# A change to a kernel

A Trainium2 kernel in raw Bass. Each change is traced through the code before it is run; then its result is given, and at the end why.

## The inputs

From the reference program:

~~~python
kernel_name = 'mk_sandwich_d4_jaxref_r4_fef1c5'
~~~

The reference program's inputs, by name, type and shape:

~~~text
L0_attn_x: float32 [8, 512, 256]
L0_attn_norm1_w: float32 [256]
L0_attn_norm2_w: float32 [256]
L0_attn_conv_w: float32 [256, 4]
L0_attn_conv_b: float32 [256]
L0_attn_wq: float32 [256, 256]
L0_attn_wk: float32 [256, 256]
L0_attn_wv: float32 [256, 256]
L0_attn_wb: float32 [256, 16]
L0_attn_wa: float32 [256, 16]
L0_attn_wo: float32 [256, 256]
L0_attn_wg: float32 [256, 691]
L0_attn_wu: float32 [256, 691]
L0_attn_wd: float32 [691, 256]
L0_ffn_router_w: float32 [256, 16]
L0_ffn_wg_r: float32 [16, 256, 64]
L0_ffn_wu_r: float32 [16, 256, 64]
L0_ffn_wd_r: float32 [16, 64, 256]
L0_ffn_wg_s: float32 [2, 256, 128]
L0_ffn_wu_s: float32 [2, 256, 128]
L0_ffn_wd_s: float32 [2, 128, 256]
L1_attn_fw_in_w: float32 [1024, 256]
L1_attn_fw_conv_w: float32 [512, 1, 4]
L1_attn_fw_conv_b: float32 [512]
L1_attn_fw_xproj_w: float32 [48, 512]
L1_attn_fw_dt_w: float32 [512, 16]
L1_attn_fw_dt_b: float32 [512]
L1_attn_fw_Alog: float32 [512, 16]
L1_attn_fw_Dp: float32 [512]
L1_attn_fw_out_w: float32 [256, 512]
L1_attn_bw_in_w: float32 [1024, 256]
L1_attn_bw_conv_w: float32 [512, 1, 4]
L1_attn_bw_conv_b: float32 [512]
L1_attn_bw_xproj_w: float32 [48, 512]
L1_attn_bw_dt_w: float32 [512, 16]
L1_attn_bw_dt_b: float32 [512]
L1_attn_bw_Alog: float32 [512, 16]
L1_attn_bw_Dp: float32 [512]
L1_attn_bw_out_w: float32 [256, 512]
L1_attn_proj_w: float32 [256, 512]
L1_attn_proj_b: float32 [256]
L1_attn_ln_w: float32 [256]
L1_attn_ln_b: float32 [256]
L1_ffn_router_w: float32 [8, 256]
L1_ffn_w1: float32 [8, 512, 256]
L1_ffn_w2: float32 [8, 256, 512]
L2_attn_W_hash: float32 [256, 16]
L2_attn_W_q: float32 [256, 256]
L2_attn_b_q: float32 [256]
L2_attn_W_v: float32 [256, 256]
L2_attn_b_v: float32 [256]
L2_attn_W_o: float32 [256, 256]
L2_attn_b_o: float32 [256]
L2_ffn_CB: float32 [256, 256]
L2_ffn_SCB: float32 [256]
L2_ffn_bias: float32 [256]
L3_attn_w_attn: float32 [256, 768]
L3_attn_w_proj: float32 [256, 256]
L3_attn_decay_raw: float32 [16]
L3_ffn_w_freq_real: float32 [256, 256]
L3_ffn_w_freq_imag: float32 [256, 256]
L3_ffn_bias: float32 [256]
~~~

## The kernel

This version passes the check below. Parts that the changes do not touch are left out, as marked.

~~~python
from contextlib import ExitStack
import numpy as np
import concourse.bass as bass
from concourse import mybir
F32 = mybir.dt.float32
BF16 = mybir.dt.bfloat16
I32 = mybir.dt.int32
U32 = mybir.dt.uint32
ALU = mybir.AluOpType
ACT = mybir.ActivationFunctionType
AX = mybir.AxisListType
P = 128
BATCH, SEQ, DIM = 8, 512, 256
# ... lines 14 to 18 left out
class Chain:
    def __init__(self, eng, sem):
        self.eng, self.sem, self.n = eng, sem, 0
    def mark(self, ins):
        self.n += 1
        return ins.then_inc(self.sem, 1)
# ... lines 25 to 27 left out
    def link(self, ins):
        self.mark(ins)
        self.wait()
    def restart(self):
        self.wait()
        self.eng.sem_clear(self.sem)
        self.n = 0
class Signals:
    def __init__(self, nc, ctx, layer):
        self.nc, self.ctx, self.layer, self.taken = nc, ctx, layer, []
    def __call__(self, name):
        self.taken.append(self.ctx.enter_context(self.nc.semaphore(f"{self.layer}_{name}")))
# ... lines 40 to 43 left out
    def clear(self):
        with self.nc.Block() as block:
            @block.sync
            def _(sp):
                for sem in self.taken:
# ... lines 49 to 52 left out
        sb = lambda name, shape, dt=F32: ctx.enter_context(nc.sbuf_tensor(name, shape, dt))
        self.X = sb("X", [P, NT, DIM])
        self.ident = sb("ident", [P, P])
# ... lines 56 to 59 left out
        self.tmp = sb("tmp", [P, TPB, DIM])
# ... lines 61 to 69 left out
    chain.mark(dve.scalar_tensor_tensor(out=y, in0=t, scalar=1.5, in1=y, op0=ALU.subtract, op1=ALU.mult))
# ... lines 71 to 78 left out
def norm_stage(dve, chain, core, tiles, stage, eps=LN_EPS):
# ... lines 80 to 82 left out
    elif stage == 1:
# ... lines 84 to 101 left out
        last = dve.tensor_scalar(xn[:, j, :], tiles[j], core.mv[:, j, 0:1], core.rs[:, 0, j:j + 1], ALU.subtract, ALU.mult)
# ... lines 103 to 106 left out
def back_stage(dve, chain, core, b, y, stage, y_read=None):
# ... lines 108 to 111 left out
    for j in range(TPB):
        last = dve.tensor_scalar(core.tmp[:, j, :], y[:, j, :], core.mv[:, j, 0:1], core.rs[:, 0, j:j + 1],
# ... lines 114 to 121 left out
    chain.mark(dve.tensor_tensor(xb, xb, core.tmp[:, :, :], ALU.add))
def back(dve, chain, core, b, y, y_read=None):
    for stage in range(NORM_STAGES):
        back_stage(dve, chain, core, b, y, stage, y_read)
def transposes(pe, core, xn, pt, sent):
    for j in range(TPB):
        for k in range(KC):
            last = pe.transpose(pt[:, k, j * P:(j + 1) * P], xn[:, j, k * P:(k + 1) * P], core.ident[:, :])
    last.then_inc(sent, 1)
def row_of(ap):
    return ap.rearrange("(a n) -> a n", a=1)
def prologue(core, ctx, x_dram):
    nc = core.nc
    core.first_loaded, core.x_loaded = (ctx.enter_context(nc.semaphore(n)) for n in ("first_loaded", "x_loaded"))
    blank = ctx.enter_context(nc.semaphore("ident_steps"))
    with nc.Block() as block:
        @block.sync
        def _(sp):
            for rows, tiles, done in ((slice(0, 1), slice(0, TPB), core.first_loaded), (slice(1, BATCH), slice(TPB, NT), core.x_loaded)):
                sp.dma_start(core.X[:, tiles, :], x_dram[rows].rearrange("b (j p) d -> p (b j) d", p=P)).then_inc(done, 16)
        @block.gpsimd
        def _(pool):
            pool.memset(core.ident[:, :], 0.0).then_inc(blank, 1)
            pool.wait_ge(blank, 1)
            pool.affine_select(out=core.ident[:, :], in_=core.ident[:, :], compare_op=ALU.not_equal, fill=1.0,
                               base=0, pattern=[[-1, P]], channel_multiplier=1).then_inc(blank, 1)
            pool.wait_ge(blank, 2)
            pool.tensor_copy(core.ident_bf[:, :], core.ident[:, :]).then_inc(blank, 1)
# ... lines 150 to 152 left out
def epilogue(core, out_dram, rows=range(BATCH)):
    nc = core.nc
    with nc.semaphore("x_stored") as x_stored, nc.Block() as block:
# ... lines 156 to 160 left out
def delta_project(core, qkv, gates, conv_w_dram, conv_b_dram, norm_w_dram, w_dram):
# ... lines 162 to 164 left out
    HEADS, HD = 16, 16
    QK = 2 * DIM
    with ExitStack() as ctx:
        sb = lambda n, shape, dt=F32: ctx.enter_context(nc.sbuf_tensor(f"{name}_{n}", shape, dt))
        ps = lambda n, shape: ctx.enter_context(nc.psum_tensor(f"{name}_{n}", shape, F32))
        sem = Signals(nc, ctx, name)
# ... lines 171 to 176 left out
        sq = sb("sq", [P, TPB, 2 * HD, HEADS])
        norm = sb("norm", [P, 5, TPB * QK // HD])
        x_scale = sb("x_scale", [P, 2, TPB])
        gate_bias = sb("gate_bias", [P, 2])
        pt = ps("pt", [P, KC, SEQ])
        pq = ps("pq", [P, 2, 2, SEQ])
# ... lines 183 to 185 left out
        chain_dve = sem("chain_dve")
# ... lines 187 to 215 left out
        def _(act):
            act.wait_ge(loaded, 16 * 4)
            act.wait_ge(consts, 2)
            def copy_input(b):
                act.wait_ge(turned, b + 1)
                wait_from(act, conv_ready, KC * b)
                for k in range(KC):
                    last = act.activation(xs[:, k, K - 1:], pt[:, k, :], ACT.Copy, scale=nw[:, k:k + 1])
                last.then_inc(xs_ready, 1)
            def row(b, last=False, more=True):
# ... lines 226 to 230 left out
                for j in range(TPB):
                    act.wait_ge(tile_ready, TPB * b + j + 1)
                    heads = bass.ds(HEADS * b, HEADS)
                    for c in range(3):
                        src = pq[:, j % 2, c // 2, c % 2 * DIM:c % 2 * DIM + DIM].rearrange("p (h e) -> p e h", e=HD)
                        act.activation(qkv[:, j, c * HD:(c + 1) * HD, heads], src, ACT.Copy).then_inc(qk_ready if c == 1 else tile_read, 1)
                    for c in range(2):
                        at = DIM + c * HEADS
                        done = act.activation(gates[:, j, c, heads], pq[:, j % 2, 1, at:at + HEADS], ACT.Sigmoid,
# ... lines 240 to 246 left out
        def _(pool):
# ... lines 248 to 250 left out
            def row(b):
                pool.wait_ge(qk_ready, TPB * (b + 1))
                wait_from(pool, qk_done, b)
                own = qkv[:, :, 0:2 * HD, bass.ds(HEADS * b, HEADS)]
                pool.tensor_tensor(sq[:, :, :, :], own, own, ALU.mult).then_inc(sq_ready, 1)
            row(0)
            with pool.Fori(1, BATCH) as b:
                row(b)
        @block.vector
        def _(dve):
            chain = Chain(dve, chain_dve)
# ... lines 262 to 287 left out
                        else:
                            chain.mark(ins)
                    if tap < K - 2:
                        chain.wait()
            def lengths(b):
                dve.wait_ge(sq_ready, b + 1)
                chain.link(dve.tensor_reduce(norm[:, 1, :].rearrange("p (g h) -> p g h", h=HEADS), sq[:, :, :, :].rearrange("p j (c e) h -> p (j c) h e", e=HD), AX.X, ALU.add))
                chain.link(dve.tensor_scalar(norm[:, 2, :], norm[:, 1, :], 1e-6, None, ALU.add))
                rsqrt(dve, chain, norm[:, 0, :], norm[:, 2, :], norm[:, 3, :], norm[:, 4, :])
                for c in range(2):
                    part = qkv[:, :, c * HD:(c + 1) * HD, bass.ds(HEADS * b, HEADS)]
                    scale = norm[:, 0, :].rearrange("p (j c h) -> p j c h", j=TPB, c=2)[:, :, c, :]
                    last = dve.tensor_tensor(part, part, scale.unsqueeze(2).broadcast_to([P, TPB, HD, HEADS]), ALU.mult)
                last.then_inc(qk_done, 1)
            def row(b, last=False, more=True):
                if not last:
                    convolve(b + 1)
                lengths(b)
                if more:
                    dve.wait_ge(turned, b + 2)
                    front_rms(b + 2)
                chain.restart()
            dve.wait_ge(core.first_loaded, 16)
            front_rms(0)
            dve.wait_ge(loaded, 16 * 4)
            convolve(0)
            dve.wait_ge(turned, 1)
            dve.wait_ge(core.x_loaded, 16)
            front_rms(1)
            chain.restart()
            rows_but_two(dve, row)
def rows_but_two(eng, row):
    row(0)
    with eng.Fori(1, BATCH - 2) as b:
        row(b)
    row(BATCH - 2, more=False)
    row(BATCH - 1, last=True, more=False)
def delta_recurrence(core, qkv, gates):
    nc = core.nc
# ... lines 327 to 438 stand in the diff
                    for i, half in enumerate(halves):
                        if t % G > 0:
# ... lines 441 to 448 stand in the diff
                        chain.mark(dve.tensor_reduce(d[:, t % 2, half], prod[:, now, half, :], AX.X, ALU.add))
                    for i, half in enumerate(halves):
                        after(3 + i)
                        chain.mark(dve.tensor_tensor(outer[:, half, :], d[:, t % 2, half].unsqueeze(2).broadcast_to([P, HALF, HD]),
                                                     key(0), ALU.mult))
# ... lines 454 to 465 stand in the diff
def delta_finish(core, o, wo_dram, norm_w_dram, wg_dram, wu_dram, wd_dram):
    nc = core.nc
    AT_OUTPUTS, AT_MIX, AT_NORMALISED = 0, 1, 4
    name = "fin"
    HEADS, HD = 16, 16
    I = wg_dram.shape[1]
    NB = -(-I // P)
    sizes = [min(P, I - P * m) for m in range(NB)]
    with ExitStack() as ctx:
        sb = lambda n, shape, dt=F32: ctx.enter_context(nc.sbuf_tensor(f"{name}_{n}", shape, dt))
        ps = lambda n, shape: ctx.enter_context(nc.psum_tensor(f"{name}_{n}", shape, F32))
        sem = Signals(nc, ctx, name)
        xn = sb("xn", [P, TPB, DIM])
        os = sb("os", [P, TPB, DIM])
        oT = sb("oT", [P, KC, SEQ])
        h, hn = sb("h", [P, 2, TPB, DIM]), sb("hn", [P, TPB, DIM])
        hnT = sb("hnT", [P, 2, KC, SEQ])
        y = sb("y", [P, TPB, DIM])
        act_g, mid = sb("act_g", [P, 2, SEQ]), sb("mid", [P, 2, SEQ])
        wo, wg, wu = sb("wo", [P, KC, DIM]), sb("wg", [P, KC, I]), sb("wu", [P, KC, I])
        wd, nw = sb("wd", [P, NB, DIM]), sb("nw", [P, KC])
        sq = sb("sq", [P, TPB])
        pt = ps("pt", [P, KC, SEQ])
        pgu = ps("pgu", [P, 2, 2, SEQ])
        py = ps("py", [P, TPB, DIM])
        loaded = sem("loaded")
        os_ready, o_sent, oT_ready, mix_ready, hn_ready, hn_sent, hnT_ready = (
            sem(n) for n in ("os_ready", "o_sent", "oT_ready", "mix_ready", "hn_ready", "hn_sent", "hnT_ready"))
        gu_ready, silu_ready, mid_ready, y_ready, y_read, chain_dve = (
            sem(n) for n in ("gu_ready", "silu_ready", "mid_ready", "y_ready", "y_read", "chain_dve"))
        block = sem.block()
        @block.sync
        def _(sp):
            sp.dma_start(wo[:, :, :], wo_dram.rearrange("(k p) n -> p k n", p=P)).then_inc(loaded, 16)
            sp.dma_start(wg[:, :, :], wg_dram.rearrange("(k p) n -> p k n", p=P)).then_inc(loaded, 16)
            sp.dma_start(wu[:, :, :], wu_dram.rearrange("(k p) n -> p k n", p=P)).then_inc(loaded, 16)
            for m in range(NB):
                sp.dma_start(wd[0:sizes[m], m, :], wd_dram[P * m:P * m + sizes[m], :]).then_inc(loaded, 16)
            with nc.allow_non_contiguous_dma(reason="a short vector"):
                sp.dma_start(nw[:, :], norm_w_dram.rearrange("(k p) -> p k", p=P)).then_inc(loaded, 16)
        LOADS = 16 * (4 + NB)
        @block.gpsimd
        def _(pool):
            def row(b):
                wait_from(pool, o_sent, b)
                pool.tensor_copy(os[:, :, :].rearrange("p j (h e) -> p j h e", e=HD),
                                 o[:, :, :, bass.ds(HEADS * b, HEADS)].rearrange("p j e h -> p j h e")).then_inc(os_ready, 1)
            row(0)
            with pool.Fori(1, BATCH) as b:
                row(b)
        @block.tensor
        def _(pe):
            def turn_outputs(b):
                pe.wait_ge(os_ready, b + 1)
                wait_from(pe, hnT_ready, b)
                transposes(pe, core, os, pt, o_sent)
# ... lines 522 to 566 left out
        def _(act):
            def copy_outputs(b):
                act.wait_ge(o_sent, b + 1)
                wait_from(act, mix_ready, b)
                act.activation(oT[:, :, :], pt[:, :, :], ACT.Copy).then_inc(oT_ready, 1)
            def copy_normalised(b, p):
                act.wait_ge(hn_sent, b + 1)
                wait_from(act, y_ready, b - 1)
                for k in range(KC):
                    last = act.activation(hnT[:, p, k, :], pt[:, k, :], ACT.Copy, scale=nw[:, k:k + 1])
# ... lines 577 to 591 left out
        def _(dve):
            chain = Chain(dve, chain_dve)
# ... lines 594 to 600 left out
            def normalise(b, p, part):
                own = h[:, p]
                rs = core.rs
                step = lambda stage: rsqrt_stage(dve, chain, rs[:, 0, :], rs[:, 1, :], rs[:, 2, :], rs[:, 3, :], stage)
                if part == 0:
                    dve.wait_ge(mix_ready, b + 1)
                    chain.link(dve.tensor_tensor(own[:, :, :], xn[:, :, :], pt[:, :, :].rearrange("p a (j n) -> p (a j) n", j=2), ALU.add))
                    for j in range(TPB):
                        chain.mark(dve.bn_stats(core.stats[:, j, :], own[:, j, :]))
                elif part == 1:
# ... lines 611 to 619 left out
                else:
# ... lines 621 to 623 left out
                    for j in range(TPB):
                        ins = dve.tensor_scalar(hn[:, j, :], own[:, j, :], rs[:, 0, j:j + 1], None, ALU.mult)
                    ins.then_inc(hn_ready, 1)
            def row(b, p, first=False, last=False, more=True):
# ... lines 628 to 641 left out
                chain.restart()
# ... lines 643 to 645 left out
            chain.restart()
            rows_in_pairs(dve, row)
def delta_layer(core, conv_w, conv_b, norm1_w, norm2_w, wqkvba, wo, wg, wu, wd):
    nc = core.nc
    with ExitStack() as ctx:
        qkv = ctx.enter_context(nc.sbuf_tensor("qkv", [P, TPB, 48, P], F32))
        gates = ctx.enter_context(nc.sbuf_tensor("gates", [P, TPB, 2, P], F32))
        delta_project(core, qkv, gates, conv_w, conv_b, norm1_w, wqkvba)
        delta_recurrence(core, qkv, gates)
        delta_finish(core, qkv[:, :, 0:16, :], wo, norm2_w, wg, wu, wd)
def wait_from(eng, sem, value):
    if not isinstance(value, int) or value > 0:
        eng.wait_ge(sem, value)
def fused_moe_layer(core, router_dram, wg_dram, wu_dram, wd_dram, spread_dram):
    nc = core.nc
    E = router_dram.shape[1]
    NB = wg_dram.shape[1] // P
    ROWS = spread_dram.shape[0]
    AT_TURN, AT_LOGITS, AT_WEIGHTS = 3, 5, 7
    name = "moe0"
    with ExitStack() as ctx:
        sb = lambda n, shape, dt=F32: ctx.enter_context(nc.sbuf_tensor(f"{name}_{n}", shape, dt))
        ps = lambda n, shape: ctx.enter_context(nc.psum_tensor(f"{name}_{n}", shape, F32))
        sem = Signals(nc, ctx, name)
# ... lines 670 to 674 left out
        spread = sb("spread", [ROWS, NB, P])
# ... lines 676 to 679 left out
        at = sb("at", [P, TPB, 8], U32)
# ... lines 681 to 687 left out
        pgu = ps("pgu", [P, 2, 2, SEQ])
        pr = ps("pr", [P, SEQ])
        spare = ps("spare", [P, SEQ])
        py = ps("py", [P, TPB, DIM])
# ... lines 692 to 696 left out
        y_ready, y_read, chain_dve = sem("y_ready"), sem("y_read"), sem("chain_dve")
        block = sem.block()
        @block.sync
        def _(sp):
            sp.dma_start(wr[:, :, :], router_dram.rearrange("(k p) n -> p k n", p=P)).then_inc(router_loaded, 16)
            sp.dma_start(spread[:, :, :], spread_dram).then_inc(loaded, 16)
# ... lines 703 to 706 left out
        def _(pool):
            pool.iota(number[:, :], pattern=[[1, E]], base=0, channel_multiplier=0,
# ... lines 709 to 713 left out
        def _(pe):
# ... lines 715 to 735 left out
            def row(b, p, first=False, last=False, more=True):
                def up(m):
# ... lines 738 to 746 left out
                    pe.matmul(pr[:, :], spread[:, m, :], combT[:, p, :], start=True, stop=True).then_inc(gu_ready, 1)
# ... lines 748 to 776 left out
        def _(act):
            def copy_input(b, p, k):
                act.wait_ge(turned, KC * b + k + 1)
                wait_from(act, y_ready, b - 1)
                act.activation(xT[:, p, k, :], spare[:, :], ACT.Copy).then_inc(xT_ready, 1)
# ... lines 782 to 784 left out
            def copy_weights(b, p):
                act.wait_ge(combT_sent, b + 1)
                act.activation(combT[:, p, :], spare[0:ROWS, :], ACT.Copy).then_inc(combT_ready, 1)
# ... lines 788 to 863 left out
def row_stats(dve, chain, core, first, end, ready):
    own = slice(first, end)
# ... lines 866 to 871 left out
    y, v, half, t = (core.row_rs[:, i, own] for i in range(4))
# ... lines 873 to 894 left out
def finish(dve, chain, core, b, y, rows, stages=range(FINISH_STAGES)):
    for stage in stages:
        finish_stage(dve, chain, core, b, y, rows, stage)
def row_stats(dve, chain, core, first, end, ready):
    own = slice(first, end)
# ... lines 900 to 905 left out
    y, v, half, t = (core.row_rs[:, i, own] for i in range(4))
# ... lines 907 to 928 left out
def finish(dve, chain, core, b, y, rows, stages=range(FINISH_STAGES)):
    for stage in stages:
        finish_stage(dve, chain, core, b, y, rows, stage)
def mamba_direction(core, name, flipped, c_dram, part_dram, w, proj_dram, post=None):
    nc = core.nc
    CI = w["Alog"].shape[0] // P
    N = w["Alog"].shape[1]
# ... lines 936 to 938 left out
    Q = 2
    NQ = N // Q
    STEPS = NQ * CI
    REUSE = 4
# ... lines 943 to 951 left out
    with ExitStack() as ctx:
        sb = lambda n, shape, dt=F32: ctx.enter_context(nc.sbuf_tensor(f"{name}_{n}", shape, dt))
        ps = lambda n, shape: ctx.enter_context(nc.psum_tensor(f"{name}_{n}", shape, F32))
        sem = Signals(nc, ctx, name)
# ... lines 956 to 970 left out
        G = sb("G", [P, REUSE, Q, SEQ])
# ... lines 972 to 977 left out
        py = ps("py", [P, 2, SEQ])
# ... lines 979 to 984 left out
        (pick_half, conv_part, xn_ready, turned, xT_ready, x_ready, xi_ready, tap_ready, conv_ready, u_ready, z_ready, z_read, sz_ready, xd_ready, xd_copied, xd_read,
         dt_ready, dt_read, w_ready, rest_ready, ln_ready, log_ready, delta_ready, du_ready, c_stored, high_less, mid_ready, low_ready,
         b_sent, dA_ready, g_ready, scanned, hc_ready, summed, y_ready,
         out_ready, cat_ready, proj_ready, proj_read, stored, fetched, early_fetched, stats_ready, chain_dve, chain_act) = (sem(n) for n in names)
# ... lines 989 to 998 left out
        def _(sp):
            for dst, src in ((alog, w["Alog"]), (in_w, w["in_w"]), (cw, w["conv_w"])):
                sp.dma_start(dst[:, :, :], src.rearrange("(k p) n -> p k n", p=P)).then_inc(loaded, 16)
# ... lines 1002 to 1004 left out
            for dst, src in ((xproj_w, w["xproj_w"]), (out_w, w["out_w"]), (proj, proj_dram)):
                sp.dma_start(dst[:, :, :], src.rearrange("(k p) n -> p k n", p=P)).then_inc(late_loaded, 16)
            sp.dma_start(dt_w[:, :], w["dt_w"]).then_inc(late_loaded, 16)
            if post:
                for i, v in enumerate(post):
                    sp.dma_start(rows[:, i, :], row_of(v).broadcast_to([P, DIM])).then_inc(late_loaded, 16)
# ... lines 1011 to 1013 left out
            def row(b):
                sp.wait_ge(c_stored, 16 * (b + 1))
                for s in range(STEPS):
                    q = s % NQ
                    wait_from(sp, hc_ready, STEPS * b + s - RING + 1)
                    sp.dma_start(Cs[:, s % RING, :, :], c_dram[b % 2, Q * q:Q * q + Q, :].rearrange("(a n) t -> a (n t)", a=1)
                                 .broadcast_to([P, Q * SEQ])).then_inc(c_loaded[s % RING], 16)
# ... lines 1021 to 1169 left out
        def _(act):
# ... lines 1171 to 1184 left out
            def head(b, p, s):
# ... lines 1186 to 1205 left out
                if s == ACT_AT["xd"]:
# ... lines 1207 to 1209 left out
                    act.activation(xd[:, :], pw[0:XD, 0, :], ACT.Copy).then_inc(xd_copied, 1)
                    act.activation(parts[0:XD, p, :], pw[0:XD, 0, :], ACT.Copy).then_inc(xd_read, 1)
                if s == ACT_AT["mid"]:
                    act.wait_ge(high_less, b + 1)
                    act.activation(parts[64:XD, p, :], rest[64:XD, :], ACT.Copy).then_inc(mid_ready, 1)
# ... lines 1215 to 1232 left out
                if s in ACT_AT["z"]:
# ... lines 1234 to 1236 left out
                    act.activation(sz[:, p, c, :], pw[:, 1 - c % 2, :], ACT.Copy).then_inc(z_read, 1)
# ... lines 1238 to 1266 left out
        def _(pool):
            def convolve(b, p, at):
                c, back_by = at // (K - 1), at % (K - 1) + 1
                taps = (e[:, :, :], delta[:, p, :, :])[c % 2]
                own = u[:, p, c, back_by:]
# ... lines 1272 to 1286 left out
            def split(b, p, s):
                pool.wait_ge(xd_read, b + 1)
                wait_from(pool, log_ready, b)
                pool.wait_ge(consts, 3)
                wait_from(pool, hc_ready, STEPS * (b - 1) + s + 1)
                pool.tensor_tensor(rest[64:XD, :], xd[64:XD, :], parts[64:XD, p, :], ALU.subtract).then_inc(high_less, 1)
                pool.wait_ge(high_less, b + 1)
# ... lines 1294 to 1317 left out
            def row(b, p, first=False, last=False, more=True):
                for s in range(STEPS):
                    pool.wait_ge(scanned, STEPS * b + s + 1)
                    pool.wait_ge(c_loaded[s % RING], 16 * (STEPS // RING) * b + 16 * (s // RING + 1))
                    pool.tensor_tensor(G[:, s % REUSE, :, :], G[:, s % REUSE, :, :], Cs[:, s % RING, :, :], ALU.mult).then_inc(hc_ready, 1)
# ... lines 1323 to 1329 left out
            spread = lambda at: core.ident_bf[:, at:at + N].unsqueeze(2).broadcast_to([P, N, P])
            pool.tensor_tensor(pick[:, :, :], spread(32), spread(64), ALU.add).then_inc(pick_half, 1)
            pool.wait_ge(pick_half, 1)
            pool.tensor_tensor(pick[:, :, :], pick[:, :, :], spread(96), ALU.add).then_inc(consts, 1)
            pool.wait_ge(loaded, LOADS)
            for c in range(CI):
                pool.tensor_tensor(skip[:, c, :], core.ident[:, :], vec[:, 2, c:c + 1].broadcast_to([P, P]), ALU.mult).then_inc(consts, 1)
# ... lines 1337 to 1341 left out
        def _(dve):
# ... lines 1343 to 1357 left out
            def tail(b, s):
# ... lines 1359 to 1363 left out
                if s in DVE_AT["end"]:
# ... lines 1365 to 1367 left out
                    own = y[:, 2 * half:2 * half + 2, :]
                    if not post:
                        wait_from(dve, stored, 16 * b)
                        dve.tensor_copy(own, pp).then_inc(proj_read, 1)
                    else:
                        dve.wait_ge(fetched, 16 * b + 16)
                        dve.tensor_tensor(own, pp, own, ALU.add).then_inc(proj_read, 1)
# ... lines 1375 to 1424 left out
    row(0, 0, first=True)
# ... lines 1426 to 1435 left out
    part = nc.dram_tensor("part", (P, NT, DIM), F32, kind="Internal").ap()
# ... lines 1437 to 1439 left out
def expert_mlp_layer(core, router_dram, w1_dram, w2_dram, part_dram, post):
# ... lines 1441 to 1446 left out
    with ExitStack() as ctx:
        sb = lambda n, shape, dt=F32: ctx.enter_context(nc.sbuf_tensor(f"{name}_{n}", shape, dt))
        ps = lambda n, shape: ctx.enter_context(nc.psum_tensor(f"{name}_{n}", shape, F32))
        sem = Signals(nc, ctx, name)
# ... lines 1451 to 1457 left out
        at = sb("at", [P, TPB, 8], U32)
# ... lines 1459 to 1469 left out
        py = ps("py", [P, 2, TPB, DIM])
# ... lines 1471 to 1474 left out
        up_ready, h_ready, y_ready, y_read, chain_dve = sem("up_ready"), sem("h_ready"), sem("y_ready"), sem("y_read"), sem("chain_dve")
# ... lines 1476 to 1478 left out
        def _(sp):
# ... lines 1480 to 1486 left out
            for i, v in enumerate(post):
                sp.dma_start(rows[:, i, :], row_of(v).broadcast_to([P, DIM])).then_inc(rows_loaded, 16)
# ... lines 1489 to 1543 left out
        def _(act):
            def copy_input(b, p):
                act.wait_ge(turned, b + 1)
                wait_from(act, y_ready, E * (b - 1))
                act.activation(xT[:, p, :, :], pt[:, :, :], ACT.Copy).then_inc(xT_ready, 1)
# ... lines 1549 to 1626 left out
def bucket_attention_layer(core, hash_dram, wq_dram, bq_dram, wv_dram, bv_dram, wo_dram, bo_dram, limits_dram, pick_dram):
    nc = core.nc
    name = "lsh"
    HEADS, HD = 8, 32
    SPAN = P // HEADS
    BIG = 1e30
    SCALE = float(np.float32(1.0) / np.sqrt(HD).astype(np.float32))
    UNITS = HEADS * TPB
    QUADS, GROUPS = 4, 2
# ... lines 1636 to 1650 left out
    def rounds_of(first=False, last=False, more=True, tail=False):
# ... lines 1652 to 1661 left out
    def rounds_in(slot, b, p, first, last, more, tail):
        if slot not in SLOT_OF_ROUND:
            return []
        kind, part = ROUNDS[SLOT_OF_ROUND.index(slot)]
        present = rounds_of(first, last, more, tail)
        if (kind, part) not in present:
            return []
        number = rounds_before(b) + present.index((kind, part))
        own = (-1, 1 - p) if part else (0, p)
# ... lines 1671 to 1682 left out
    with ExitStack() as ctx:
        sb = lambda n, shape, dt=F32: ctx.enter_context(nc.sbuf_tensor(f"{name}_{n}", shape, dt))
        ps = lambda n, shape: ctx.enter_context(nc.psum_tensor(f"{name}_{n}", shape, F32))
# ... lines 1686 to 1700 left out
        before = sb("before", [P, COUNTS, SEQ], BF16)
# ... lines 1702 to 1710 left out
        pick, recipT, spread = sb("pick", [QUADS, P]), sb("recipT", [QUADS, SEQ]), sb("spread", [P, SEQ])
# ... lines 1712 to 1719 left out
        sem = Signals(nc, ctx, name)
# ... lines 1721 to 1723 left out
        parts_dram = nc.dram_tensor("lsh_query_parts", (3, HEADS, HD, SEQ), BF16, kind="Internal").ap()
# ... lines 1725 to 1729 left out
        def _(sp):
            for dst, src in ((wh, hash_dram), (wq, wq_dram), (wv, wv_dram), (wo, wo_dram)):
                sp.dma_start(dst[:, :, :], src.rearrange("(k p) n -> p k n", p=P)).then_inc(s.loaded, 16)
            with nc.allow_non_contiguous_dma(reason="a short vector"):
                sp.dma_start(bq[:, :], bq_dram.rearrange("(k p) -> p k", p=P)).then_inc(s.loaded, 16)
            for i, vec in enumerate((bv_dram, bo_dram)):
                sp.dma_start(rows[:, i, :], row_of(vec).broadcast_to([P, DIM])).then_inc(s.loaded, 16)
# ... lines 1737 to 1753 left out
            def angles(b, heads):
# ... lines 1755 to 1758 left out
                for h in heads:
                    wait_from(sp, s.compared, UNITS * (b - 1) + UNITS // 2 * (h % 2 + 1))
                    sp.dma_start(others[:, h, :], angle_dram[b % 2, h:h + 1, :].broadcast_to([P, SEQ])).then_inc(others_ready[h], 16)
# ... lines 1762 to 1775 left out
        def _(pool):
# ... lines 1777 to 1783 left out
            def tie(b, block):
                at = block % 2 * QUADS
# ... lines 1786 to 1789 left out
            def split(b, m):
                n = KC * b + m + 1
                pool.wait_ge(s.spare_taken, q_round(b, m) + 1)
                wait_from(pool, s.parts_stored, 48 * b)
                pool.tensor_copy(parts[:, 0, m, :], q[:, m, :]).then_inc(s.high_ready, 1)
                pool.wait_ge(s.high_ready, n)
                pool.tensor_tensor(rest[:, :], q[:, m, :], parts[:, 0, m, :], ALU.subtract).then_inc(s.rest_ready, 1)
                pool.wait_ge(s.rest_ready, n)
                pool.tensor_copy(parts[:, 1, m, :], rest[:, :]).then_inc(s.mid_ready, 1)
                pool.wait_ge(s.mid_ready, n)
                pool.tensor_tensor(parts[:, 2, m, :], rest[:, :], parts[:, 1, m, :], ALU.subtract).then_inc(s.parts_ready, 1)
                pool.wait_ge(s.parts_ready, n)
# ... lines 1802 to 1813 left out
        def _(pe):
            def long_step(kind, part, p, step):
                if kind == "q":
                    return pe.matmul(spare[:, :], wq[:, step, part * P:(part + 1) * P], xT[:, p, step, :], start=step == 0, stop=step == 1)
                at = (2 * part + step) * P
# ... lines 1819 to 1823 left out
            def use_spare(number, kind, part, b, p, steps=(0, 1)):
                long = kind in ("q", "v", "y")
                if kind == "y" and 0 in steps:
                    pe.wait_ge(s.oT_ready, GROUPS * (b + 1))
# ... lines 1828 to 1852 left out
                if kind == "sum":
                    pe.wait_ge(s.sums_ready, GROUPS * b + part + 1)
# ... lines 1855 to 1859 left out
            def count(b, block):
# ... lines 1861 to 1865 left out
                for h, j, at in heads:
                    own = slice(h // 2 * 2 * SPAN, (h // 2 + 1) * 2 * SPAN)
                    pe.matmul(ranks[own, :], mine[:, h, own], before[:, at, :], start=block == 0, stop=False, skip_group_check=True)
                for h, j, at in heads:
                    own = slice(h // 2 * 2 * SPAN, (h // 2 + 1) * 2 * SPAN)
# ... lines 1871 to 1873 left out
            def scores(b, p, n):
# ... lines 1875 to 1882 left out
                own = slice(i * P, (i + 1) * P)
                for turn in range(2):
                    pe.matmul(pscore[:, n % 2, :], stack[:, turn, 0, h, own], stack[:, turn, 1, h, :], start=turn == 0, stop=False)
                pe.matmul(pscore[:, n % 2, :], hot[group, p, own], cold[group, p, h % 2, :], start=False, stop=True).then_inc(s.score_ready, 1)
            def turn(b, n):
                pe.wait_ge(s.exp_ready, UNITS * b + n + 1)
                wait_from(pe, s.copied, UNITS * b + n - 1)
# ... lines 1890 to 1892 left out
            def weigh(b, p, block, j):
                g, i = block // TPB, block % TPB
                if j == 0:
                    pe.wait_ge(s.copied, UNITS * b + QUADS * (block + 1))
                if i == j == 0:
                    wait_from(pe, s.oT_ready, GROUPS * (b - 1) + g + 1)
# ... lines 1899 to 1905 left out
            def row(b, p, first=False, last=False, more=True, tail=False):
                for n in range(UNITS if not tail else SLOTS_IN_TAIL):
                    old = lambda lag: (b, p, n - lag) if n >= lag else (b - 1, 1 - p, n - lag + UNITS)
                    if not tail:
                        scores(b, p, n)
                    if (n >= 3 or not first) and not (tail and n >= 3):
                        at, _, item = old(3)
# ... lines 1913 to 1916 left out
                    if (n >= 8 or not first) and not (tail and n >= 8):
                        ob, op, at = old(8)
# ... lines 1919 to 1934 left out
        def _(act):
            def take_spare(number, kind, part, b, p):
# ... lines 1937 to 1939 left out
                if kind == "x":
                    act.activation(xT[:, p, part, :], spare[:, :], ACT.Copy).then_inc(s.spare_taken, 1)
# ... lines 1942 to 1944 left out
                if kind == "angle":
                    wait_from(act, s.angles_stored, 16 * b)
                    act.activation(angleT[:, :], spare[0:HEADS, :], ACT.Copy).then_inc(s.spare_taken, 1)
                if kind == "sum":
                    act.activation(recipT[:, :], spare[0:QUADS, :], ACT.Copy).then_inc(s.spare_taken, 1)
                if kind == "spread":
                    wait_from(act, s.oT_ready, GROUPS * b + part)
# ... lines 1952 to 1977 left out
        def _(dve):
# ... lines 1979 to 1995 left out
            def compare(b, p, n):
                h, j = counting(n)
                own, edge = angle[:, p, j, h:h + 1], (j + 1) * P
# ... lines 1999 to 2005 left out
            def equal(b, p, block):
                side, j, at = block // TPB, block % TPB, block % 2 * QUADS
# ... lines 2008 to 2011 left out
                own = angle[:, p, j, side::2].unsqueeze(2).broadcast_to([P, QUADS, P])
# ... lines 2013 to 2025 left out
            def invert(b, p, g):
                dve.wait_ge(s.exp_ready, UNITS * b + UNITS // GROUPS * (g + 1))
                own = slice(QUADS * g, QUADS * (g + 1))
# ... lines 2029 to 2067 left out
def decay_attention_layer(core, wqk_dram, wv_dram, wo_dram, decay_dram, log_dist_dram, pick_dram):
    nc = core.nc
    name = "causal"
    HEADS, HD, ROOM = 16, 16, 32
    GROUPS, QUADS = 2, P // ROOM
    PER_GROUP = HEADS // GROUPS
    SIDES = ((0, 0, 1, 1, 0, 2, 1, 2), (0, 1, 0, 1, 2, 0, 2, 1))
    QKC = 2 * DIM // P
    BIG, LARGEST = 1e30, 3e38
    UNITS = HEADS * TPB
# ... lines 2078 to 2084 left out
    with ExitStack() as ctx:
        sb = lambda n, shape, dt=F32: ctx.enter_context(nc.sbuf_tensor(f"{name}_{n}", shape, dt))
        ps = lambda n, shape: ctx.enter_context(nc.psum_tensor(f"{name}_{n}", shape, F32))
# ... lines 2088 to 2092 left out
        after = sb("after", [P, P])
# ... lines 2094 to 2111 left out
        sem = Signals(nc, ctx, name)
        s = type("Semaphores", (), {n: sem(n) for n in names})
        parts_dram = nc.dram_tensor("qk_parts", (3, 2 * HEADS, HD, SEQ), BF16, kind="Internal").ap()
# ... lines 2115 to 2117 left out
        def _(sp):
# ... lines 2119 to 2123 left out
            for b in range(BATCH):
# ... lines 2125 to 2130 left out
                for half, done in enumerate((s.early_loaded, s.late_loaded)):
                    wait_from(sp, s.score_ready, UNITS * b - (UNITS // 2 if half == 0 else 0))
                    heads = slice(half * HEADS // 2, (half + 1) * HEADS // 2)
                    for side in range(2):
                        for row, part in enumerate(SIDES[side]):
                            src = parts_dram[part, side * HEADS:(side + 1) * HEADS][heads]
# ... lines 2137 to 2156 left out
        def _(pe):
            def scores(b, n):
                h, i = unit(n)
                width = (i + 1) * P
# ... lines 2161 to 2226 left out
            def slot(b, p, n, first=False, last=False, tail=False):
                old = lambda lag: (b, n - lag) if n >= lag else (b - 1, n - lag + UNITS)
# ... lines 2229 to 2268 left out
        def _(act):
# ... lines 2270 to 2297 left out
            def copy_values(b, p):
# ... lines 2299 to 2301 left out
                src = pt[:, :, :].rearrange("p a (j q two e) -> p (a j) q two e", j=2, two=2, e=HD)
# ... lines 2303 to 2305 left out
            def slot(b, p, n, first=False, last=False, tail=False):
                old = lambda lag: (b, n - lag) if n >= lag else (b - 1, n - lag + UNITS)
# ... lines 2308 to 2347 left out
        def _(dve):
# ... lines 2349 to 2362 left out
            def decayed(b, n):
                h, i = unit(n)
                width = (i + 1) * P
# ... lines 2366 to 2368 left out
                dve.tensor_tensor_reduce(out=prob[:, n % 4, 0:width], in0=far[:, h, SEQ - width:], in1=pscore[:, n % 2, 0:width],
                                         scale=1.0, scalar=LARGEST, op0=ALU.add, op1=ALU.min,
                                         accum_out=top[:, n % 4:n % 4 + 1]).then_inc(s.top_ready, 1)
            def invert_sums(b, g):
                dve.wait_ge(s.exp_ready, UNITS * b + UNITS // GROUPS * (g + 1))
                own = slice(PER_GROUP * g, PER_GROUP * (g + 1))
# ... lines 2375 to 2417 left out
def linear_layer(core, name, w_dram, scale_dram, bias_dram, dft=None, out_dram=None):
    nc = core.nc
    with ExitStack() as ctx:
        sb = lambda n, shape, dt=F32: ctx.enter_context(nc.sbuf_tensor(f"{name}_{n}", shape, dt))
        sem = Signals(nc, ctx, name)
# ... lines 2423 to 2426 left out
        scale = sb("scale", [P, DIM])
# ... lines 2428 to 2432 left out
        pt = ctx.enter_context(nc.psum_tensor(f"{name}_pt", [P, KC, SEQ], F32))
        py = ctx.enter_context(nc.psum_tensor(f"{name}_py", [P, TPB, DIM], F32))
        loaded, w_ready, w_acc = sem("loaded"), sem("w_ready"), sem("w_acc")
        xn_ready, turned, xT_ready, y_ready, y_read = (sem(n) for n in ("xn_ready", "turned", "xT_ready", "y_ready", "y_read"))
        chain_dve = sem("chain_dve")
# ... lines 2438 to 2533 left out
        core = Core(nc, ctx)
# ... lines 2535 to 2539 left out
        part = mamba_layer(core, side("fw"), side("bw"), a["l1a_proj"], a["l1a_proj_b"], a["l1a_ln_w"], a["l1a_ln_b"])
# ... lines 2541 to 2553 left out
    spread = np.zeros((32, 10, P), np.float32)
# ... lines 2555 to 2600 left out
    qkv = v["L3_attn_w_attn"]
# ... lines 2602 to 2617 left out
~~~

## The check

Each version is built for the chip and then run in the instruction-level simulator with its race detector on. The run must end, and the outputs must be finite and agree with the reference within bounds. A version can fail by a data race, a semaphore race, a deadlock, NaN or inf, wrong values, a read of memory that it has not written, or a refusal by the build. The simulator fills memory that was never written with NaN and refuses most reads of bytes that still belong to an earlier tile.

## Change 1, to the kernel above

~~~diff
--- before.py
+++ after.py
@@ -327,112 +327,149 @@
     name = "scan"
     HEADS, HD = 16, 16
     SPANS = SEQ // P
-    GROUPS = 3 * HD // 4
+    HP = P // 2
+    PARTS = 2 * SPANS
+    DIMS = 8
+    GROUPS = 3 * HD // DIMS
     G = 4
-    TURNS = P // G
+    TURNS = HP // G
     HALF = HD // 2
+    AT_CONVERT, AT_SCALE, AT_OUT = 4, 11, 12
     with ExitStack() as ctx:
         sb = lambda n, shape, dt=F32: ctx.enter_context(nc.sbuf_tensor(f"{name}_{n}", shape, dt))
         ps = lambda n, shape: ctx.enter_context(nc.psum_tensor(f"{name}_{n}", shape, F32))
         sem = Signals(nc, ctx, name)
-        kqv = sb("kqv", [P, P, 4, HD])
-        ba = sb("ba", [P, 3, P])
+        kqv = sb("kqv", [P, 2, HP, 4, HD])
+        ba = sb("ba", [P, 2, 3, HP])
         prod = sb("prod", [P, 2 * G, HD, HD + 1])
-        d = sb("d", [P, 2, HD])
         outer = sb("outer", [P, HD, HD])
-        states = sb("states", [P, 2 * G, HD, HD])
-        times_q = sb("times_q", [P, G, HD, HD])
-        o = sb("o", [P, P, HD])
-        pk = ps("pk", [P, 4, 4, P])
-        po = ps("po", [P, 4, 4, P])
-        names = "sent taken scaled filled states_ready states_used o_sent o_taken chain_dve chain_pool".split()
-        sent, taken, scaled, filled, states_ready, states_used, o_sent, o_taken, chain_dve, chain_pool = (sem(n) for n in names)
+        seen = sb("seen", [P, 2 * G, HD, HD])
+        times_q = core.tmp[:, :, :].rearrange("p g (v k) -> p g v k", k=HD)
+        o = sb("o", [P, 2, P, HD])
+        states = ps("states", [P, 2 * G, HD, HD])
+        d_bank = ps("d", [P, SEQ])
+        d = d_bank[:, 0:2 * HD].rearrange("p (a v) -> p a v", a=2)
+        pk = ps("pk", [P, 2, DIMS, HP])
+        po = ps("po", [P, 4, P])
+        names = "sent taken filled scaled states_ready copied states_used o_sent o_taken chain_dve chain_pool".split()
+        sent, taken, filled, scaled, states_ready, copied, states_used, o_sent, o_taken, chain_dve, chain_pool = (sem(n) for n in names)
         block = sem.block()
         PER = GROUPS + 1
         @block.tensor
         def _(pe):
-            for s in range(SPANS):
+            def convert(h):
+                s, own = h // 2, slice(h % 2 * HP, (h % 2 + 1) * HP)
                 for g in range(PER):
-                    n = PER * s + g
-                    wait_from(pe, taken, n - 3)
+                    n = PER * h + g
+                    wait_from(pe, taken, n - 1)
+                    for i in range(DIMS if g < GROUPS else 2):
+                        src = qkv[own, s, g * DIMS + i, :] if g < GROUPS else gates[own, s, i, :]
+                        last = pe.transpose(pk[:, n % 2, i, :], src, core.ident[own, own])
+                    last.then_inc(sent, 1)
+            def turn_out(s):
+                for g in range(HD // 4):
+                    pe.wait_ge(states_used, 2 * TURNS * (s + 1))
+                    wait_from(pe, o_taken, 4 * s + g)
                     for i in range(4):
-                        if g < GROUPS:
-                            src = qkv[:, s, g * 4 + i, :]
-                        elif i < 2:
-                            src = gates[:, s, i, :]
-                        else:
-                            continue
-                        last = pe.transpose(pk[:, n % 4, i, :], src, core.ident[:, :])
-                    last.then_inc(sent, 1)
-                for g in range(HD // 4):
-                    pe.wait_ge(states_used, TURNS * (s + 1))
-                    wait_from(pe, o_taken, 4 * (s - 1) + g + 1)
-                    for i in range(4):
-                        last = pe.transpose(po[:, g, i, :], o[:, :, 4 * g + i], core.ident[:, :])
+                        last = pe.transpose(po[:, i, :], o[:, s % 2, :, 4 * g + i], core.ident[:, :])
                     last.then_inc(o_sent, 1)
+            convert(0)
+            for h in range(PARTS):
+                if h + 1 < PARTS:
+                    convert(h + 1)
+                if h >= 2 and h % 2 == 0:
+                    turn_out(h // 2 - 1)
+            turn_out(SPANS - 1)
         @block.scalar
         def _(act):
-            for s in range(SPANS):
-                wait_from(act, states_used, TURNS * s)
-                for g in range(PER):
-                    n = PER * s + g
-                    act.wait_ge(sent, n + 1)
-                    if g < GROUPS:
-                        part, at = (1, 0, 2)[g // 4], g % 4 * 4
-                        act.activation(kqv[:, :, part, at:at + 4].rearrange("p t i -> p i t"), pk[:, n % 4, :, :],
-                                       ACT.Copy).then_inc(taken, 1)
-                    else:
-                        act.activation(ba[:, 0:2, :], pk[:, n % 4, 0:2, :], ACT.Copy).then_inc(taken, 1)
-                act.wait_ge(scaled, s + 1)
+            def convert(h, g):
+                n = PER * h + g
+                if g == 0:
+                    wait_from(act, states_used, TURNS * (h - 1))
+                act.wait_ge(sent, n + 1)
+                if g < GROUPS:
+                    part, at = (1, 0, 2)[g // 2], g % 2 * DIMS
+                    act.activation(kqv[:, h % 2, :, part, at:at + DIMS].rearrange("p t i -> p i t"), pk[:, n % 2, :, :],
+                                   ACT.Copy).then_inc(taken, 1)
+                else:
+                    act.activation(ba[:, h % 2, 0:2, :], pk[:, n % 2, 0:2, :], ACT.Copy)
+                    act.activation(ba[:, h % 2, 2, :], pk[:, n % 2, 0, :], ACT.Copy, scale=-1.0).then_inc(taken, 1)
+            def fill(h, g):
+                n = TURNS * h + g
+                if g == 0:
+                    act.wait_ge(scaled, h + 1)
+                wait_from(act, states_ready, n - 1)
+                act.activation(prod[:, n % 2 * G:(n % 2 + 1) * G, :, HD], kqv[:, h % 2, g * G:(g + 1) * G, 2, :], ACT.Copy).then_inc(filled, 1)
+            def copy_states(n):
+                own = slice(n % 2 * G, (n % 2 + 1) * G)
+                act.wait_ge(states_ready, n + 1)
+                wait_from(act, states_used, n - 1)
+                act.activation(seen[:, own, :, :], states[:, own, :, :], ACT.Copy).then_inc(copied, 1)
+            def take_out(s, g):
+                act.wait_ge(o_sent, 4 * s + g + 1)
+                act.activation(qkv[:, s, 4 * g:4 * g + 4, :], po[:, :, :], ACT.Copy).then_inc(o_taken, 1)
+            for g in range(PER):
+                convert(0, g)
+            for h in range(PARTS):
                 for g in range(TURNS):
-                    wait_from(act, states_ready, TURNS * s + g - 1)
-                    act.activation(prod[:, g % 2 * G:(g % 2 + 1) * G, :, HD], kqv[:, g * G:(g + 1) * G, 2, :], ACT.Copy).then_inc(filled, 1)
-                for g in range(4):
-                    act.wait_ge(o_sent, 4 * s + g + 1)
-                    last = act.activation(qkv[:, s, 4 * g:4 * g + 4, :], po[:, g, :, :], ACT.Copy)
-                    last.then_inc(o_taken, 1)
+                    fill(h, g)
+                    if h + g > 0:
+                        copy_states(TURNS * h + g - 1)
+                    if AT_CONVERT <= g < AT_CONVERT + PER and h + 1 < PARTS:
+                        convert(h + 1, g - AT_CONVERT)
+                    if h >= 2 and h % 2 == 0 and AT_OUT <= g < AT_OUT + 4:
+                        take_out(h // 2 - 1, g - AT_OUT)
+            copy_states(TURNS * PARTS - 1)
+            for g in range(4):
+                take_out(SPANS - 1, g)
         @block.gpsimd
         def _(pool):
             chain = Chain(pool, chain_pool)
-            def span(s):
+            def scale(h):
+                pool.wait_ge(taken, PER * (h + 1))
+                own = kqv[:, h % 2, :, :, :]
+                beta, alpha, less = (ba[:, h % 2, i, :] for i in range(3))
+                spread = lambda row: row.unsqueeze(2).broadcast_to([P, HP, HD])
+                chain.link(pool.tensor_tensor(less, less, alpha, ALU.mult))
+                chain.link(pool.tensor_tensor(own[:, :, 3, :], own[:, :, 0, :], spread(less), ALU.mult))
+                pool.tensor_tensor(own[:, :, 2, :], own[:, :, 2, :], spread(beta), ALU.mult).then_inc(scaled, 1)
+            def outputs(h, g):
+                n = TURNS * h + g
+                pool.wait_ge(copied, n + 1)
+                if h % 2 == 0 and g == 0:
+                    wait_from(pool, o_sent, 4 * (h // 2 - 1))
+                tokens = slice(g * G, (g + 1) * G)
+                chain.link(pool.tensor_tensor(times_q[:, :, :, :], seen[:, n % 2 * G:(n % 2 + 1) * G, :, :],
+                                              kqv[:, h % 2, tokens, 1, :].unsqueeze(2).broadcast_to([P, G, HD, HD]), ALU.mult))
+                width = HD // 2
+                while width > 1:
+                    chain.link(pool.tensor_tensor(times_q[:, :, :, 0:width], times_q[:, :, :, 0:width],
+                                                  times_q[:, :, :, width:2 * width], ALU.add))
+                    width //= 2
+                at = h % 2 * HP + g * G
+                pool.tensor_tensor(o[:, h // 2 % 2, at:at + G, :], times_q[:, :, :, 0], times_q[:, :, :, 1], ALU.add).then_inc(states_used, 1)
+                pool.wait_ge(states_used, n + 1)
+            scale(0)
+            for h in range(PARTS):
                 for g in range(TURNS):
-                    pool.wait_ge(states_ready, TURNS * s + g + 1)
-                    if g == 0:
-                        wait_from(pool, o_sent, 4 * s)
-                    tokens = slice(g * G, (g + 1) * G)
-                    chain.link(pool.tensor_tensor(times_q[:, :, :, :], states[:, g % 2 * G:(g % 2 + 1) * G, :, :],
-                                                  kqv[:, tokens, 1, :].unsqueeze(2).broadcast_to([P, G, HD, HD]), ALU.mult))
-                    width = HD // 2
-                    while width > 1:
-                        chain.link(pool.tensor_tensor(times_q[:, :, :, 0:width], times_q[:, :, :, 0:width],
-                                                      times_q[:, :, :, width:2 * width], ALU.add))
-                        width //= 2
-                    if g == TURNS - 1:
-                        chain.restart()
-                    pool.tensor_tensor(o[:, tokens, :], times_q[:, :, :, 0], times_q[:, :, :, 1], ALU.add).then_inc(states_used, 1)
-                    pool.wait_ge(states_used, TURNS * s + g + 1)
-            span(0)
-            with pool.Fori(1, SPANS) as s:
-                span(s)
+                    outputs(h, g)
+                    if g == AT_SCALE and h + 1 < PARTS:
+                        scale(h + 1)
         @block.vector
         def _(dve):
             chain = Chain(dve, chain_dve)
             chain.mark(dve.memset(states[:, 2 * G - 1, :, :], 0.0))
             def span(s):
-                dve.wait_ge(taken, PER * (s + 1))
-                beta, alpha = ba[:, 0, :], ba[:, 1, :]
-                spread = lambda row: row.unsqueeze(2).broadcast_to([P, P, HD])
-                chain.link(dve.scalar_tensor_tensor(out=ba[:, 2, :], in0=beta, scalar=-1.0, in1=alpha, op0=ALU.mult, op1=ALU.mult))
-                chain.mark(dve.tensor_tensor(kqv[:, :, 3, :], kqv[:, :, 0, :], spread(ba[:, 2, :]), ALU.mult))
-                dve.tensor_tensor(kqv[:, :, 2, :], kqv[:, :, 2, :], spread(beta), ALU.mult).then_inc(scaled, 1)
-                chain.restart()
                 for t in range(P):
-                    g, now, old = t // G, t % (2 * G), (t - 1) % (2 * G)
+                    part, at = t // HP, t % HP
+                    n, now, old = t // G, t % (2 * G), (t - 1) % (2 * G)
+                    if at == 0:
+                        dve.wait_ge(scaled, 2 * s + part + 1)
                     if t % G == 0:
-                        dve.wait_ge(filled, TURNS * s + g + 1)
-                        wait_from(dve, states_used, TURNS * s + g - 1)
+                        dve.wait_ge(filled, 2 * TURNS * s + n + 1)
+                        wait_from(dve, copied, 2 * TURNS * s + n - 1)
                     halves = [slice(i * HALF, (i + 1) * HALF) for i in range(2)]
-                    key = lambda i: kqv[:, t, i, :].unsqueeze(1).broadcast_to([P, HALF, HD])
+                    key = lambda i: kqv[:, part, at, i, :].unsqueeze(1).broadcast_to([P, HALF, HD])
                     base = chain.n
                     def after(step):
                         dve.wait_ge(chain_dve, base + step)
@@ -441,8 +478,11 @@
                             after(i - 1)
                         elif t > 0 and i == 0:
                             after(0)
-                        elif t > 0:
-                            dve.wait_ge(states_ready, TURNS * s + g)
+                        elif i == 0:
+                            chain.restart()
+                            base = 0
+                        else:
+                            wait_from(dve, states_ready, 2 * TURNS * s + n)
                         chain.mark(dve.tensor_tensor(prod[:, now, half, 0:HD], states[:, old, half, :], key(3), ALU.mult))
                     for i, half in enumerate(halves):
                         after(1 + i)
@@ -454,12 +494,11 @@
                     for i, half in enumerate(halves):
                         after(5 + i)
                         ins = dve.scalar_tensor_tensor(out=states[:, now, half, :], in0=states[:, old, half, :],
-                                                       scalar=ba[:, 1, t:t + 1], in1=outer[:, half, :], op0=ALU.mult, op1=ALU.add)
+                                                       scalar=ba[:, part, 1, at:at + 1], in1=outer[:, half, :], op0=ALU.mult, op1=ALU.add)
                         if t % G == G - 1 and i == 1:
                             ins.then_inc(states_ready, 1)
                         else:
                             chain.mark(ins)
-                chain.restart()
             span(0)
             with dve.Fori(1, SPANS) as s:
                 span(s)
~~~

### Trace

1. Diff in order.
 - Constants: HP=64, PARTS=8, DIMS=8, GROUPS=6, PER=7, TURNS=16; AT_CONVERT=4, AT_SCALE=11, AT_OUT=12.
 - Buffers: `kqv` and `ba` are split in two parts; `states` and `d` move to PSUM; `seen` is new; `times_q` becomes a view of `core.tmp`; `o` doubles; `pk` and `po` shrink. The semaphore `copied` is new.
 - PE: `convert(h)` on half tiles, `turn_out(s)` delayed.
 - ACT: convert, fill, `copy_states` and `take_out` interleaved.
 - Pool: `scale` and `outputs`, unrolled.
 - DVE: scaling removed, waits on `scaled` and `copied`, restart moved to t=0, new indices.

2. PSUM space. `states` is 8·256·4 = 8192 B, `d_bank` 2048, `pk` 2·8·64·4 = 4096, `po` 2048: 16384 B, exactly eight banks. `delta_finish` also fills eight (pt 2, pgu 4, py 2), so the core holds none. It fits.

3. SBUF growth. `o` adds 8192, `times_q` gives back 4096, `d` 128, and `seen` replaces `states`: +3968 B. Visible total: qkv 98304, gates 4096, kqv 32768, ba 1536, prod 8704, outer 1024, seen 8192, o 16384, X 32768, ident 512, tmp 4096 = 208384 B. Against about 208 KiB that leaves about 4,400 B. `ident_bf` needs about 256, and `stats`, `mv` and the row statistics look small, but their declarations are left out. This risk is small and not fully closable.

4. Operand legality. `states` as in0 with `key(3)` in SBUF, `d` with `key(0)`, and `states[old]` with `outer` each have one PSUM tensor input. All PSUM writes are fp32. Pool reads `seen`, `kqv`, `ba` and `times_q`, all SBUF. The transpose input `qkv[own, s, i, :]` is [64,128], `core.ident[own, own]` is [64,64] with the same start partition 0 or 64, and the output is [128,64]. The identity block is the diagonal one. All legal.

5. `pk` and row tiles. Slot n%2 is one bank. PE waits `taken >= n-1`, so group n-2 has left. At the h=0/h=1 seam, n=6 uses bank 0 and n=7 bank 1; n=8 returns to bank 0 after `taken>=7`. Rows 0–63 and rows 64–127 therefore never write one bank together.

6. Conversion indices. g=0,1 go to q (part 1), 2,3 to k, 4,5 to v, at 0 or 8; g=6 is beta and alpha. `ba[...,2,:]` gets -beta, and Pool multiplies it by alpha with a link. The result is -beta·alpha, the old value. `taken` rides on the second activation of ACT's FIFO queue.

7. Is `kqv[:, h%2]` overwritten early? `convert(2,0)` waits `states_used>=16`: all of part 0 is output, which needs `copied`, hence `states_ready`. DVE and Pool reads of part 0 are over; ACT's fill reads precede `copy_states(15)` in its own queue, so `copied` covers them too. For h=7 the wait is 96, parts 0–5. The Pool write of slot 3 in `scale(h+1)` follows `outputs(h,11)`, where `copied>=16h+12`. Closed.

8. DVE counts. In span 0, t=0 waits `scaled>=1` and `filled>=1`; t=64 (n=16) waits `scaled>=2`, `filled>=17`, `copied>=15`. In span 3, n=31 waits `filled>=128`, `copied>=126`. Writing group n reuses group n-2, which `copied>=n-1` covers.

9. Does the moved restart break the loop? The memset leaves chain.n=1; t=0 waits, clears and sets base=0. A span marks 128·8-32 = 992. The Fori body is built with 992, waits for it, clears, and ends at 992 again, so every trip agrees. The `after` closure reads the new base. For i=1 at t=0 the wait is `states_ready>=32s`; in span 0 it is skipped, but restart has waited for the memset. The semaphore has no other user.

10. Fill and seen. `fill` n waits `states_ready>=n-1`, so DVE is done with `prod` of group n-2. `copy_states(n)` waits `states_used>=n-1`, so `outputs(n-2)` has read `seen`. `seen` is written before its first read through `copied>=n+1`.

11. Deadlock? ACT does fill(n), then copy(n-1). DVE needs only filled n+1 and copied n-1. ACT converts part h+1 at g=4..10; Pool scales at g=11 with `taken>=7(h+2)`, already complete; `copied>=16h+12` arrives at ACT's g=12. `fill(h+1,0)` then finds `scaled>=h+2`. At h=0, PE stops at n=9 for `taken>=8`, which ACT gives at g=4. No cycle.

12. Outputs. At h=2 PE does convert(3), then `turn_out(0)` with `states_used>=32`; each po reuse needs `o_taken>=4s+g`, given by ACT at g=12..15. Pool at h=4 waits `o_sent>=4` before reusing `o` slot 0, and at h=6 waits 8. The last `turn_out(3)` needs 128, and Pool supplies 8·16=128. `take_out` writes `qkv` span s after both its halves were converted.

13. Pool chain: four links per output plus two per scale give 528 with no clear. Each wait names its exact count and only Pool increments. `times_q` reuse waits on `states_used>=n+1`. `core.tmp` has no other user in this block.

14. Bank conflict in `states`? Two slots share a bank. Group 0 is banks 0–1, group 1 banks 2–3. ACT copying group n-1 runs beside DVE writes in the other two banks. At t=4, however, DVE reads slot 3 (bank 1) while ACT, released by `states_ready>=1`, reads slots 0–3. The Trainium skill's page on PSUM says ScalarE and VectorE reads of one bank and quadrant collide too. Neither access writes, so no address race exists; whether the detector reports pairs of reads is not shown by the code. This is the one open danger.

15. Weighing: counts, indices and reuse waits all close. The riskiest new access is ACT's `states[:, own, :, :]` read; against writes it is closed by `wait_from(dve, copied, 2 * TURNS * s + n - 1)`, but against DVE's read of the old slot nothing orders it. A pass is forecast, with a bank conflict as the main alternative and SBUF space as a minor one.

Verdict before the run: it passes the check (chance of passing: 66 in 100).

### Result

The version failed with a data race.

~~~text
PsumBankConflict: PSUM bank conflict (core 0): Activation READ(scan_states) and the earlier DVE READ(scan_states) both use PSUM bank 1, partitions 0-31, and nothing orders them: the earlier instruction is DVE instruction #563 and engine Activation is only synchronized with DVE instructions through #561.
Prior Instruction I-4014 : DVE TensorTensor wait:S[scan_states_ready]>=1 out=[dt.float32@scan_prod_set+1224:[[2176, 128], [17, 8], [1, 16]]] in=[dt.float32@scan_states_set+896:[[2048, 128], [1, 128]], dt.float32@scan_kqv_set+304:[[8192, 128], [0, 8], [1, 16]]] op=AluOpType.mult  update:S[scan_chain_dve]++1
Current Instruction I-1698 : ACT Activation wait:S[scan_states_ready]>=1 out=[dt.float32@scan_seen_set:[[2048, 128], [1, 1024]]] in=[dt.float32@scan_states_set:[[2048, 128], [1, 1024]], 0, 1, 0] func=ActivationFunctionType.Copy  update:S[scan_copied]++1
~~~

## Trying a fix

Step 14 found it: DVE #563 is the i == 1 product at t=4, reading `states` slot 3 in bank 1; `states_ready>=1` synchronizes Activation only through #561. `copy_states` needs a signal from the next group's first token, after its last read of `old`.

~~~diff
--- before.py
+++ after.py
@@ -352,6 +352,6 @@
         pk = ps("pk", [P, 2, DIMS, HP])
         po = ps("po", [P, 4, P])
-        names = "sent taken filled scaled states_ready copied states_used o_sent o_taken chain_dve chain_pool".split()
-        sent, taken, filled, scaled, states_ready, copied, states_used, o_sent, o_taken, chain_dve, chain_pool = (sem(n) for n in names)
+        names = "sent taken filled scaled states_ready passed copied states_used o_sent o_taken chain_dve chain_pool".split()
+        sent, taken, filled, scaled, states_ready, passed, copied, states_used, o_sent, o_taken, chain_dve, chain_pool = (sem(n) for n in names)
         block = sem.block()
         PER = GROUPS + 1
@@ -403,5 +403,8 @@
             def copy_states(n):
                 own = slice(n % 2 * G, (n % 2 + 1) * G)
-                act.wait_ge(states_ready, n + 1)
+                if n + 1 < TURNS * PARTS:
+                    act.wait_ge(passed, n + 2)
+                else:
+                    act.wait_ge(states_ready, n + 1)
                 wait_from(act, states_used, n - 1)
                 act.activation(seen[:, own, :, :], states[:, own, :, :], ACT.Copy).then_inc(copied, 1)
@@ -475,8 +478,10 @@
                         dve.wait_ge(chain_dve, base + step)
                     for i, half in enumerate(halves):
-                        if t % G > 0:
+                        if t % G > 1:
                             after(i - 1)
                         elif t > 0 and i == 0:
                             after(0)
+                        elif t % G == 1:
+                            dve.wait_ge(passed, 2 * TURNS * s + n + 1)
                         elif i == 0:
                             chain.restart()
@@ -496,5 +501,7 @@
                         ins = dve.scalar_tensor_tensor(out=states[:, now, half, :], in0=states[:, old, half, :],
                                                        scalar=ba[:, part, 1, at:at + 1], in1=outer[:, half, :], op0=ALU.mult, op1=ALU.add)
-                        if t % G == G - 1 and i == 1:
+                        if t % G == 0 and i == 1:
+                            ins.then_inc(passed, 1)
+                        elif t % G == G - 1 and i == 1:
                             ins.then_inc(states_ready, 1)
                         else:
~~~

`passed` reaches n+2 after the first token of group n+1, the last to touch group n's banks before `copied` allows their reuse. ACT issues fill(n+1) before copy(n), so that token can run. The chain now marks 960 per span, and every loop trip agrees; t % G == 1 waits `after(0)` and `passed`. The final copy keeps `states_ready`. A miscounted wait or a fault hidden behind this early stop remains the risk. Chance of passing: 83 in 100.

The patched version passed the check.

The run confirms that the patch removes the conflict and deadlocks nowhere; the patched version was not run on a chip. The patch cures the fault by ordering the missing pair. It gives up the overlap of each copy but the last with the next group's first token, and what ACT has queued behind the copy waits with it. Making DVE wait on `copied` before reading `old` would also order the pair, at the cost of more overlap; that was not tried. The hunks were tested together, so no single one is proven alone.

## Why change 1 failed

Accesses by two engines to one PSUM bank and quadrant can collide when nothing orders them, two reads included: the rule comes from the message and the Trainium skill's PSUM page. Before the change `states` lay in SBUF and Pool read it there, so the shared read of the carried-over slot needed no order.

On hardware the results would be at risk: that page measured ScalarE-read with VectorE-read raising the error, mostly with wrong data. This kernel was not run on a chip.

The trace in hindsight. Step 14 had the pair and cited the skill page that counts reads against reads. It then set the finding aside because "whether the detector reports pairs of reads is not shown by the code". The page settles the hardware rule, so a certain lack of ordering should have outranked the closed counts.

Step 15 repeated that "nothing orders" the pair and still forecast a pass. Step 8's line that `copied>=n-1` covers reuse holds for the writes; the read of slot `(t - 1) % (2 * G)` at each group's first token is outside it.

The counts of eight banks, 208384 visible bytes, 992 chain marks and 528 Pool links stand on recount for the failing version. The patched version marks 960 per span, because each of 32 first tokens now gives one increment to `passed`. That the restart is safe rests on `Chain.wait`, whose body is left out and is taken to wait for the count `n`.

To carry over. When a buffer read by two engines moves from SBUF to PSUM, list every pair of accesses by bank and quadrant, reads against reads included, and check above all the carried-over slot that the producer reads again just after signalling its group ready.
